# A change to a kernel

A Trainium2 kernel in raw Bass. Each change is traced through the code before it is run; then its result is given, and at the end why.

## The inputs

From the reference program:

~~~python
kernel_name = 'mk_seq_postln_d1_jaxref_r8_0f6d5a'
~~~

The reference program's inputs, by name, type and shape:

~~~text
L0_attn_x: float32 [2, 1024, 512]
L0_attn_Wq: float32 [512, 512]
L0_attn_Wk: float32 [512, 128]
L0_attn_Wv: float32 [512, 128]
L0_attn_Wo: float32 [512, 512]
L0_ffn_gate_w: float32 [16, 512]
L0_ffn_w_gate_up: float32 [16, 256, 512]
L0_ffn_w_down: float32 [16, 512, 128]
L0_ffn_shared_w_gate_up: float32 [1024, 512]
L0_ffn_shared_w_down: float32 [512, 512]
~~~

## The kernel

This version passes the check below. Parts that the changes do not touch are left out, as marked.

~~~python
from contextlib import ExitStack
import concourse.bass as bass
from concourse import mybir
# ... lines 4 to 9 stand in the diff
P = 128
BATCH, SEQ, DIM = 2, 1024, 512
TOKENS = BATCH * SEQ
HEADS, KV_HEADS, HEAD = 32, 8, 16
REP = HEADS // KV_HEADS
PAIRS = HEAD // 2
KC = DIM // P
CHUNK = 512
CHUNKS = TOKENS // CHUNK
KT = SEQ // P
GROUPS = BATCH * KV_HEADS
SETS = HEADS * PAIRS // P
SET_HEADS = P // PAIRS
COLS = 7
SCALE = HEAD ** -0.5
# ... lines 25 to 30 stand in the diff
    for s in sems:
        eng.sem_inc(s, by)
def project_qkv(nc, x_t, w_qkv, cos, sin, ident_dram, q_s, k_s, m_s, values, ident, bound):
    with ExitStack() as c:
        sb = lambda n, s, d=F32: c.enter_context(nc.sbuf_tensor(n, s, d))
        sem = lambda n: c.enter_context(nc.semaphore(n))
# ... lines 37 to 57 left out
        acc = [c.enter_context(nc.psum_tensor(f"acc{j}", [P, CHUNK], F32)) for j in range(COLS)]
        small = c.enter_context(nc.psum_tensor("small", [P, CHUNK], F32))
        w_in, x_in, table_in, ident_in = [sem(f"w_in{j}") for j in range(SETS + 2)], [sem("x_in0"), sem("x_in1")], sem("table_in"), sem("ident_in")
        w_high, w_split, x_high, x_split = sem("w_high"), sem("w_split"), sem("x_high"), sem("x_split")
        projected = sem("projected")
        products, turned = sem("products"), sem("turned")
        high, low, stored = sem("high"), sem("low"), sem("stored")
        squared, summed, normed = sem("squared"), sem("summed"), sem("normed")
        norm_high, norm_low, norm_stored = sem("norm_high"), sem("norm_low"), sem("norm_stored")
        v_copied, v_turned, v_kept = sem("v_copied"), sem("v_turned"), sem("v_kept")
        made = sem("made")
        top_ready, top_turned, top_one, top_spread, top_done = [sem(f"top{j}") for j in range(5)]
        block = c.enter_context(nc.Block())
# ... lines 71 to 197 left out
        def _(pool):
            nc.gpsimd.memset(sum_heads[:], 1.0).then_inc(made, 1)
            pool.wait_ge(made, 2)
            nc.gpsimd.affine_select(out=sum_heads[:], in_=sum_heads[:], compare_op=ALU.is_ge, fill=0.0, base=0,
                                    pattern=[[-PAIRS, 32]], channel_multiplier=1).then_inc(made, 1)
            pool.wait_ge(made, 3)
            nc.gpsimd.affine_select(out=sum_heads[:], in_=sum_heads[:], compare_op=ALU.is_ge, fill=0.0, base=PAIRS - 1,
                                    pattern=[[PAIRS, 32]], channel_multiplier=-1).then_inc(made, 1)
            pool.wait_ge(made, 4)
            for n in range(1, CHUNKS):
                cols = slice(n * CHUNK, (n + 1) * CHUNK)
                pool.wait_ge(x_high, n + 1)
                pool.wait_ge(x_split, n)
                nc.gpsimd.tensor_tensor(x_lo[:, :, cols], xs[n % 2][:], x_hi[:, :, cols], ALU.subtract).then_inc(x_split, 1)
# ... lines 212 to 255 left out
def attend(nc, q_s, k_s, m_s, values, bound, o_s, d_s):
    with ExitStack() as c:
        sb = lambda n, s, d=F32: c.enter_context(nc.sbuf_tensor(n, s, d))
        sem = lambda n: c.enter_context(nc.semaphore(n))
# ... lines 260 to 268 left out
        out_ps = c.enter_context(nc.psum_tensor("out_ps", [P, SEQ], F32))
        loaded = [sem("loaded0"), sem("loaded1")]
        LOADS, STORES = 7, 2 * REP
        cap_made, blank, zero_made, ones_made, v_blank = sem("cap_made"), sem("blank"), sem("zero_made"), sem("ones_made"), sem("v_blank")
        scored, expd, masked = sem("scored"), sem("expd"), sem("masked")
        weighed = sem("weighed")
        v_staged, out_copied, out_stored = sem("v_staged"), sem("out_copied"), [sem("out_stored0"), sem("out_stored1")]
        UNIT = []
# ... lines 277 to 280 left out
        UNITS = len(UNIT)
# ... lines 282 to 308 left out
        block = c.enter_context(nc.Block())
# ... lines 310 to 348 left out
        def _(act):
            def exp_unit(g, u, first=False):
                kt, h, heads = UNIT[u]
                act.wait_ge(scored, g * UNITS + u + 1)
                if h == 0 and not (first and kt < SLOTS):
                    act.wait_ge(weighed, g * KT + kt - SLOTS + 2)
                nc.scalar.activation(prob[kt % SLOTS][:, h:h + heads, kt * P:SEQ], unit_view(ring[u % 3], kt, heads),
                                     ACT.Exp, scale=SCALE).then_inc(expd, 1)
            act.wait_ge(ones_made, 4)
            for u in range(UNITS):
                exp_unit(0, u, first=True)
            with act.Fori(1, GROUPS) as g:
                for u in range(UNITS):
                    exp_unit(g, u)
            for u in range(AHEAD):
                exp_unit(GROUPS, u)
# ... lines 365 to 418 left out
        def _(pe):
# ... lines 420 to 449 left out
            with pe.Fori(0, GROUPS // 2) as i:
                for parity in range(2):
                    g = i * 2 + parity
                    for u in range(AHEAD, UNITS + AHEAD):
                        nxt, v = divmod(u, UNITS)
                        pe.wait_ge(expd, (g + nxt) * UNITS + LAST_IN_SLOT[v] + 1)
                        if u == UNITS:
                            pe.wait_ge(loaded[1 - parity], (i + 1 + parity) * (LOADS * DMA))
# ... lines 458 to 464 stand in the diff
        ps = lambda n: c.enter_context(nc.psum_tensor(f"po_{n}", [P, CHUNK], F32))
        TILES = CHUNK // P
        wo, wo_hi, wo_lo = sb("wo", [P, KC, DIM]), sb("wo_hi", [P, KC, DIM], F32R), sb("wo_lo", [P, KC, DIM], F32R)
        wg, wg_hi, wg_lo = sb("wg", [P, KC, P]), sb("wg_hi", [P, KC, P], F32R), sb("wg_lo", [P, KC, P], F32R)
        den = sb("den", [P, HEADS * TOKENS // P])
        o_c = [sb(f"o_c{p}", [P, KC, CHUNK]) for p in range(2)]
# ... lines 471 to 473 left out
        fresh = sb("fresh", [P, TILES, DIM])
        eps = sb("eps", [P, 1])
        stats = sb("stats", [P, TILES, 6])
        moments = sb("moments", [P, TILES, 2])
# ... lines 478 to 493 stand in the diff
        wo_in, wg_in, den_in, inv_out = sem("wo_in"), sem("wg_in"), sem("den_in"), sem("inv_out")
# ... lines 495 to 509 stand in the diff
            prime(sp, a_split, by=2)
            prime(sp, added, by=TILES + 1)
            sp.dma_start(den[:], d_s.rearrange("h (a b) -> (h a) b", b=den.shape[1])).then_inc(den_in, DMA)
            sp.dma_start(wo[:], w_o.rearrange("(c p) n -> p c n", p=P)).then_inc(wo_in, DMA)
            sp.dma_start(wg[:], w_gate.rearrange("(c p) n -> p c n", p=P)).then_inc(wg_in, DMA)
# ... lines 515 to 522 stand in the diff
                    cols = bass.ds(n * CHUNK, CHUNK)
                    sp.wait_ge(a_split, n + 1)
                    sp.dma_start(o_c[p][:], o_s.rearrange("(c h) d t -> (h d) c t", c=KC)[:, :, cols]).then_inc(o_in[p], DMA)
                    for k in range(KC):
                        heads = P // HEAD
                        sp.dma_start(r_c[p][:, k, :], r_s[k * heads:(k + 1) * heads, cols].unsqueeze(1).to_broadcast(
                            [heads, HEAD, CHUNK])).then_inc(r_in[p], DMA)
# ... lines 530 to 548 stand in the diff
                    pool.wait_ge(o_in[p], (i + 1) * DMA)
                    pool.wait_ge(r_in[p], (i + 1) * (KC * DMA))
                    nc.gpsimd.tensor_tensor(o_c[p][:], o_c[p][:], r_c[p][:], ALU.mult).then_inc(divided, 1)
        @block.scalar
        def _(act):
# ... lines 554 to 559 left out
            with act.Fori(0, CHUNKS // 2) as i:
                for p in range(2):
# ... lines 562 to 565 left out
                    for step in range(TILES + 1):
                        if step < TILES:
                            act.wait_ge(averaged, n * TILES + step + 1)
                            nc.scalar.activation(spread[:, step:step + 1], moments[:, step, 1:2], ACT.Sqrt,
                                                 bias=eps[:, 0:1]).then_inc(rooted, 1)
                        if step >= 1:
                            t = step - 1
                            act.wait_ge(turned, n * TILES + t + 1)
                            nc.scalar.activation(rows[:, bass.ds(n * TILES + t, 1), :], fresh[:, t:t + 1, :], ACT.Copy)
                            nc.scalar.activation(t_hi[:, :, bass.ds(n * CHUNK + t * P, P)],
                                                 turn_ps[t % 2][:].rearrange("p (k t) -> p k t", k=KC),
                                                 ACT.Copy).then_inc(turned_high, 1)
# ... lines 578 to 589 stand in the diff
            prime(dve, turned_low, by=2)
            dve.wait_ge(den_in, DMA)
            nc.vector.reciprocal(den[:], den[:]).then_inc(inverted, 1)
            nc.vector.memset(eps[:], 1e-5).then_inc(eps_made, 1)
# ... lines 594 to 597 left out
            with dve.Fori(0, CHUNKS // 2) as i:
                for p in range(2):
# ... lines 600 to 602 left out
                    for step in range(TILES + 3):
# ... lines 604 to 628 left out
                        if step >= 3:
# ... lines 630 to 632 left out
                            nc.vector.tensor_tensor(t_lo[:, :, cols], turn_ps[t % 2][:].rearrange("p (k t) -> p k t", k=KC),
                                                    t_hi[:, :, cols], ALU.subtract).then_inc(turned_low, 1)
                    dve.wait_ge(logit_back, n + 2)
# ... lines 636 to 670 stand in the diff
            prime(pe, projected, by=TILES + 1)
            pe.wait_ge(w_split, 2)
            with pe.Fori(0, CHUNKS // 2) as i:
                for p in range(2):
                    n = i * 2 + p
                    def turn(t):
                        pe.wait_ge(turned_low, n * TILES + t + 1)
                        pe.wait_ge(normed, n * TILES + t + 1)
                        for k in range(KC):
                            last = nc.tensor.transpose(turn_ps[t % 2][:, k * P:(k + 1) * P],
                                                       fresh[:, t, k * P:(k + 1) * P], ident[:])
                        last.then_inc(turned, 1)
                    for t in range(TILES):
# ... lines 684 to 688 left out
                        for j, (k, a, b) in enumerate(terms):
                            last = nc.tensor.matmul(wo_ps[t][:], a[:, k, t * P:(t + 1) * P], b[:, k, :], start=j == 0,
# ... lines 691 to 700 left out
                    for j, (k, a, b) in enumerate(terms):
                        last = nc.tensor.matmul(logit_ps[:], a[:, k, :], b[:, k, cols], start=j == 0,
# ... lines 703 to 705 left out
                    pe.wait_ge(logit_done, n + 1)
                    for t in range(TILES):
                        last = nc.tensor.transpose(back_ps[:, t * P:(t + 1) * P], logit_t[:, t * P:(t + 1) * P],
# ... lines 709 to 725 stand in the diff
        gu_hi = [sb(f"gu_hi{p}", [P, KC, GU], F32R) for p in range(2)]
# ... lines 727 to 772 stand in the diff
            def high_weights(p, e, pair):
                act.wait_ge(w_in[p], (pair + 1) * (LOADS * DMA))
# ... lines 775 to 781 stand in the diff
                        j = n % 2
                        u = e * CHUNKS + n
                        act.wait_ge(gated, u + 1)
                        act.wait_ge(acted, u + 1)
                        nc.scalar.activation(gate[j][:], gate_ps[j][:], ACT.Silu).then_inc(silued, 1)
                        act.wait_ge(acted, u + 3)
                        act.wait_ge(downed, u * TILES + (CHUNKS - 1) * TILES + 1)
                        nc.scalar.activation(act_hi[j][:], act_f[j][:], ACT.Copy).then_inc(act_high, 1)
# ... lines 790 to 805 stand in the diff
                    nc.gpsimd.tensor_tensor(dn_lo[p][:], w_dn[p][:], dn_hi[p][:], ALU.subtract).then_inc(w_split, 1)
        @block.vector
# ... lines 808 to 844 stand in the diff
            def gate_and_up(p, e, n):
                j = n % 2
                u = e * CHUNKS + n
                if n == 0:
                    pe.wait_ge(w_split, e + 3)
                cols = slice(n * CHUNK, (n + 1) * CHUNK)
                for bank, first, done in ((gate_ps[j], 0, gated), (up_ps[j], INTER, upped)):
# ... lines 852 to 858 stand in the diff
                        last = nc.tensor.matmul(bank[:], a[:, k, first:first + INTER], b[:, k, cols], start=m == 0,
                                                stop=m == len(terms) - 1)
                    last.then_inc(done, 1)
            def down(p, e, n):
                j = n % 2
                u = e * CHUNKS + n
                pe.wait_ge(act_split, u + 1)
                for t in range(TILES):
                    pe.wait_ge(added, u * TILES + t + 1)
                    terms = ((act_hi[j], dn_hi[p]), (act_hi[j], dn_lo[p]), (act_lo[j], dn_hi[p]))
# ... lines 869 to 875 stand in the diff
                        if n + 1 < CHUNKS:
                            gate_and_up(p, e, n + 1)
                        elif not (final and p == 1):
# ... lines 879 to 894 stand in the diff
        with nc.sbuf_tensor("values", [P, TOKENS // P, P], F32) as values:
            project_qkv(nc, ins["x_t"], ins["w_qkv"], ins["cos"], ins["sin"], ins["ident"], q_s, k_s, m_s, values, ident,
# ... lines 897 to 905 stand in the diff
    x = f("L0_attn_x").reshape(TOKENS, DIM)
    w_q = f("L0_attn_Wq").reshape(DIM, SETS, SET_HEADS * PAIRS, 2)
    w_k = f("L0_attn_Wk").reshape(DIM, KV_HEADS * PAIRS, 2)
# ... lines 909 to 914 left out
    gate = np.zeros((DIM, P), np.float32)
# ... lines 916 to 932 left out
    ins = {n: nc.dram_tensor(f"in_{n}", v.shape, mybir.dt.from_np(v.dtype), kind="ExternalInput").ap() for n, v in arrays.items()}
# ... lines 934 to 937 left out
~~~

## The check

Each version is built for the chip and then run in the instruction-level simulator with its race detector on. The run must end, and the outputs must be finite and agree with the reference within bounds. A version can fail by a data race, a semaphore race, a deadlock, NaN or inf, wrong values, a read of memory that it has not written, or a refusal by the build. The simulator fills memory that was never written with NaN and refuses most reads of bytes that still belong to an earlier tile.

## Change 1, to the kernel above

~~~diff
--- before.py
+++ after.py
@@ -4,6 +4,7 @@
 F32 = mybir.dt.float32
 F32R = mybir.dt.float32r
 BF16 = mybir.dt.bfloat16
+I32 = mybir.dt.int32
 ALU = mybir.AluOpType
 ACT = mybir.ActivationFunctionType
 AX = mybir.AxisListType
@@ -25,6 +26,7 @@
 VW = 32
 EXPERTS, INTER = 16, 128
 SHARED = 512 // INTER
+SLOT_TILES = 2 * TOKENS // P + EXPERTS
 LARGEST = 3.4028234663852886e38
 DMA = 16
 def prime(eng, *sems, by=1):
@@ -458,7 +460,7 @@
                         score(parity ^ nxt, v)
                         for kt, half in weigh_after[u]:
                             weigh(parity, g, kt, half)
-def project_out(nc, x, w_o, w_gate, ident, o_s, d_s, r_s, c_s, rows, t_hi, t_lo):
+def project_out(nc, x, w_o, w_gate, ident, o_s, d_s, r_s, x_s, rows, t_hi, t_lo, logits):
     with ExitStack() as c:
         sb = lambda n, s, d=F32: c.enter_context(nc.sbuf_tensor(f"po_{n}", s, d))
         sem = lambda n: c.enter_context(nc.semaphore(f"po_{n}"))
@@ -478,16 +480,6 @@
         spread = sb("spread", [P, TILES])
         scale = sb("scale", [P, TILES])
         logit_t = sb("logit_t", [P, CHUNK])
-        logits = sb("logits", [P, TOKENS // P, EXPERTS])
-        shape = [P, TOKENS // P, EXPERTS]
-        rank = sb("rank", shape)
-        SIZE = TOKENS // P * EXPERTS
-        spare = o_c[0][:].rearrange("p c n -> p (c n)")
-        eq, cand, first, second = [spare[:, j * SIZE:(j + 1) * SIZE].rearrange("p (t e) -> p t e", e=EXPERTS) for j in range(4)]
-        weight = spare[:, 4 * SIZE:5 * SIZE]
-        top, pick, low_top, total, inv_total, w_low = [sb(n, [P, TOKENS // P]) for n in ("top", "pick", "low_top", "total", "inv_total", "w_low")]
-        weight_t = sb("weight_t", [P, 2, P])
-        ones = sb("ones", [SHARED * TOKENS // P, P])
         wo_ps = [ps(f"wo_ps{t}") for t in range(TILES)]
         turn_ps = [ps(f"turn_ps{j}") for j in range(2)]
         logit_ps, back_ps = ps("logit_ps"), ps("back_ps")
@@ -495,15 +487,14 @@
         o_in = [sem(f"o_in{p}") for p in range(2)]
         r_in = [sem(f"r_in{p}") for p in range(2)]
         x_in = [sem(f"x_in{p}") for p in range(2)]
-        inverted, eps_made, ones_made, ranked = sem("inverted"), sem("eps_made"), sem("ones_made"), sem("ranked")
+        inverted, eps_made = sem("inverted"), sem("eps_made")
         w_high, w_split = sem("w_high"), sem("w_split")
         divided, a_high, a_split = sem("divided"), sem("a_high"), sem("a_split")
         projected, added, counted, averaged, rooted, scaled, normed = [
             sem(n) for n in ("projected", "added", "counted", "averaged", "rooted", "scaled", "normed")]
         turned, turned_high, turned_low = sem("turned"), sem("turned_high"), sem("turned_low")
         gated, logit_kept, logit_back, logit_done = sem("gated"), sem("logit_kept"), sem("logit_back"), sem("logit_done")
-        chosen, lowered, exped = sem("chosen"), sem("lowered"), sem("exped")
-        weight_turned, weight_kept, weight_out, ones_out = sem("weight_turned"), sem("weight_kept"), sem("weight_out"), sem("ones_out")
+        rows_out = sem("rows_out")
         block = c.enter_context(nc.Block())
         @block.sync
         def _(sp):
@@ -515,8 +506,6 @@
             sp.wait_ge(inverted, 1)
             sp.dma_start(r_s.rearrange("h (a b) -> (h a) b", b=den.shape[1]), den[:]).then_inc(inv_out, DMA)
             sp.wait_ge(inv_out, DMA)
-            sp.wait_ge(ones_made, 1)
-            sp.dma_start(c_s[0:SHARED, :].rearrange("e (a b) -> (e a) b", b=P), ones[:]).then_inc(ones_out, DMA)
             with sp.Fori(0, CHUNKS // 2) as i:
                 for p in range(2):
                     n = i * 2 + p
@@ -530,19 +519,13 @@
                     sp.wait_ge(added, n * TILES + 1)
                     sp.dma_start(rows[:, bass.ds(n * TILES, TILES), :], x[cols, :].rearrange("(t p) d -> p t d", p=P)
                                  ).then_inc(x_in[p], DMA)
-            sp.wait_ge(weight_kept, 2)
-            for half in range(2):
-                for t in range(TOKENS // P // 2):
-                    tile = half * (TOKENS // P // 2) + t
-                    sp.dma_start(c_s[SHARED:SHARED + EXPERTS, tile * P:(tile + 1) * P],
-                                 weight_t[t * EXPERTS:(t + 1) * EXPERTS, half, :]).then_inc(weight_out, DMA)
-            sp.wait_ge(weight_out, TOKENS // P * DMA)
-            sp.wait_ge(ones_out, DMA)
+            for n in range(CHUNKS):
+                sp.wait_ge(turned_high, (n + 1) * TILES)
+                sp.dma_start(x_s[n * CHUNK:(n + 1) * CHUNK, :].rearrange("(t p) d -> p t d", p=P),
+                             rows[:, n * TILES:(n + 1) * TILES, :]).then_inc(rows_out, DMA)
+            sp.wait_ge(rows_out, CHUNKS * DMA)
         @block.gpsimd
         def _(pool):
-            nc.gpsimd.memset(ones[:], 1.0).then_inc(ones_made, 1)
-            nc.gpsimd.iota(rank[:], pattern=[[0, TOKENS // P], [-1, EXPERTS]], base=EXPERTS, channel_multiplier=0,
-                           allow_small_or_imprecise_dtypes=True).then_inc(ranked, 1)
             with pool.Fori(0, CHUNKS // 2) as i:
                 for p in range(2):
                     n = i * 2 + p
@@ -578,12 +561,6 @@
                     act.wait_ge(gated, n + 1)
                     act.wait_ge(logit_back, n + 1)
                     nc.scalar.activation(logit_t[:], logit_ps[:], ACT.Copy).then_inc(logit_kept, 1)
-            act.wait_ge(lowered, 1)
-            nc.scalar.activation(logits[:], logits[:], ACT.Exp).then_inc(exped, 1)
-            act.wait_ge(weight_turned, 2)
-            nc.scalar.activation(weight_t[:], back_ps[:, 0:2 * P].rearrange("p (a t) -> p a t", a=2), ACT.Copy
-                                 ).then_inc(weight_kept, 2)
-            act.wait_ge(weight_kept, 2)
         @block.vector
         def _(dve):
             prime(dve, logit_done)
@@ -636,35 +613,6 @@
                     nc.vector.tensor_copy(logits[:, bass.ds(n * TILES, TILES), :],
                                           back_ps[:].rearrange("p (t e) -> p t e", e=P)[:, :, 0:EXPERTS]
                                           ).then_inc(logit_done, 1)
-            wide = lambda v: v[:].unsqueeze(2).to_broadcast(shape)
-            done = 0
-            def step(made):
-                nonlocal done
-                done += 1
-                made.then_inc(chosen, 1)
-                dve.wait_ge(chosen, done)
-            def pick_largest(value, best, hot):
-                step(nc.vector.tensor_reduce(best[:], value[:], AX.X, ALU.max))
-                step(nc.vector.tensor_tensor(eq[:], value[:], wide(best), ALU.is_equal))
-                step(nc.vector.tensor_tensor(cand[:], eq[:], rank[:], ALU.mult))
-                step(nc.vector.tensor_reduce(pick[:], cand[:], AX.X, ALU.max))
-                step(nc.vector.tensor_tensor(hot[:], cand[:], wide(pick), ALU.is_equal))
-            dve.wait_ge(logit_done, CHUNKS + 1)
-            dve.wait_ge(ranked, 1)
-            step(nc.vector.tensor_reduce(top[:], logits[:], AX.X, ALU.max))
-            nc.vector.tensor_tensor(logits[:], logits[:], wide(top), ALU.subtract).then_inc(lowered, 1)
-            dve.wait_ge(exped, 1)
-            pick_largest(logits, top, first)
-            step(nc.vector.tensor_scalar(eq[:], first[:], 2.0, None, ALU.mult))
-            step(nc.vector.tensor_tensor(logits[:], logits[:], eq[:], ALU.subtract))
-            pick_largest(logits, low_top, second)
-            step(nc.vector.tensor_tensor(total[:], top[:], low_top[:], ALU.add))
-            step(nc.vector.reciprocal(inv_total[:], total[:]))
-            step(nc.vector.tensor_tensor(w_low[:], low_top[:], inv_total[:], ALU.mult))
-            step(nc.vector.tensor_tensor(eq[:], first[:], wide(inv_total), ALU.mult))
-            step(nc.vector.tensor_tensor(cand[:], second[:], wide(w_low), ALU.mult))
-            step(nc.vector.tensor_tensor(weight[:].rearrange("p (t e) -> p t e", e=EXPERTS), eq[:], cand[:], ALU.add))
-        STEPS = 1 + 5 + 2 + 5 + 6
         @block.tensor
         def _(pe):
             prime(pe, logit_back)
@@ -709,17 +657,12 @@
                                                    ident[:])
                     last.then_inc(logit_back, 1)
             pe.wait_ge(logit_done, CHUNKS + 1)
-            pe.wait_ge(chosen, STEPS)
-            for half in range(2):
-                nc.tensor.transpose(back_ps[:, half * P:(half + 1) * P], weight[:, half * P:(half + 1) * P],
-                                    ident[:]).then_inc(weight_turned, 1)
-def feed_forward(nc, w_gate_up, w_down, c_s, rows, t_hi, t_lo, out):
+def shared_expert(nc, w_gate_up, w_down, rows, t_hi, t_lo):
     with ExitStack() as c:
         sb = lambda n, s, d=F32: c.enter_context(nc.sbuf_tensor(f"ff_{n}", s, d))
         sem = lambda n: c.enter_context(nc.semaphore(f"ff_{n}"))
         ps = lambda n: c.enter_context(nc.psum_tensor(f"ff_{n}", [P, CHUNK], F32))
         TILES = CHUNK // P
-        ALL = SHARED + EXPERTS
         GU = 2 * INTER
         w_gu = [sb(f"w_gu{p}", [P, KC, GU]) for p in range(2)]
         w_dn = [sb(f"w_dn{p}", [P, DIM]) for p in range(2)]
@@ -727,46 +670,30 @@
         gu_lo = [sb(f"gu_lo{p}", [P, KC, GU], F32R) for p in range(2)]
         dn_hi = [sb(f"dn_hi{p}", [P, DIM], F32R) for p in range(2)]
         dn_lo = [sb(f"dn_lo{p}", [P, DIM], F32R) for p in range(2)]
-        coef = [sb(f"coef{p}", [P, TOKENS]) for p in range(2)]
         gate = [sb(f"gate{j}", [P, CHUNK]) for j in range(2)]
-        up = [sb(f"up{j}", [P, CHUNK]) for j in range(2)]
         act_f = [sb(f"act_f{j}", [P, CHUNK]) for j in range(2)]
         act_hi = [sb(f"act_hi{j}", [P, CHUNK], F32R) for j in range(2)]
         act_lo = [sb(f"act_lo{j}", [P, CHUNK], F32R) for j in range(2)]
-        eps = sb("eps", [P, 1])
-        stats = sb("stats", [P, TOKENS // P, 6])
-        moments = sb("moments", [P, TOKENS // P, 2])
-        spread, scale = sb("spread", [P, TOKENS // P]), sb("scale", [P, TOKENS // P])
         gate_ps = [ps(f"gate_ps{j}") for j in range(2)]
         up_ps = [ps(f"up_ps{j}") for j in range(2)]
         y_ps = [ps(f"y_ps{t}") for t in range(TILES)]
         w_in = [sem(f"w_in{p}") for p in range(2)]
         w_high, w_split = sem("w_high"), sem("w_split")
-        gated, upped, silued, weighted = sem("gated"), sem("upped"), sem("silued"), sem("weighted")
+        gated, upped, silued = sem("gated"), sem("upped"), sem("silued")
         acted, act_high, act_split = sem("acted"), sem("act_high"), sem("act_split")
         downed, added = sem("downed"), sem("added")
-        eps_made, counted, averaged, rooted, scaled, normed = [
-            sem(n) for n in ("eps_made", "counted", "averaged", "rooted", "scaled", "normed")]
-        stored = sem("stored")
-        LOADS = 3
+        LOADS = 2
         block = c.enter_context(nc.Block())
         @block.sync
         def _(sp):
             prime(sp, w_split, by=2)
-            prime(sp, weighted, by=CHUNKS + 1)
-            with sp.Fori(0, ALL // 2) as i:
+            with sp.Fori(0, SHARED // 2) as i:
                 for p in range(2):
                     e = i * 2 + p
                     sp.wait_ge(w_split, e + 1)
                     sp.dma_start(w_gu[p][:], w_gate_up[bass.ds(e, 1)].rearrange("e (k p) n -> p (e k) n", p=P)
                                  ).then_inc(w_in[p], DMA)
                     sp.dma_start(w_dn[p][:], w_down[bass.ds(e, 1)].rearrange("e p n -> p (e n)")).then_inc(w_in[p], DMA)
-                    sp.wait_ge(weighted, e * CHUNKS + 1)
-                    sp.dma_start(coef[p][:], c_s[bass.ds(e, 1), :].to_broadcast([P, TOKENS])).then_inc(w_in[p], DMA)
-            for t in range(TOKENS // P):
-                sp.wait_ge(normed, t + 1)
-                sp.dma_start(out[t * P:(t + 1) * P, :], rows[:, t, :]).then_inc(stored, DMA)
-            sp.wait_ge(stored, TOKENS // P * DMA)
         @block.scalar
         def _(act):
             prime(act, silued, by=2)
@@ -775,7 +702,7 @@
                 act.wait_ge(downed, e * (CHUNKS * TILES) + 1)
                 nc.scalar.activation(gu_hi[p][:], w_gu[p][:], ACT.Copy)
                 nc.scalar.activation(dn_hi[p][:], w_dn[p][:], ACT.Copy).then_inc(w_high, 1)
-            def pair_of_experts(i, final=False):
+            def pair_of_parts(i, final=False):
                 for p in range(2):
                     e = i * 2 + p
                     for n in range(CHUNKS):
@@ -790,16 +717,12 @@
                         if n == 1 and not (final and p == 1):
                             high_weights(1 - p, e + 1, i + p)
             high_weights(0, 0, 0)
-            with act.Fori(0, ALL // 2 - 1) as i:
-                pair_of_experts(i)
-            pair_of_experts(ALL // 2 - 1, final=True)
-            act.wait_ge(eps_made, 1)
-            act.wait_ge(averaged, TOKENS // P)
-            nc.scalar.activation(spread[:], moments[:, :, 1], ACT.Sqrt, bias=eps[:, 0:1]).then_inc(rooted, 1)
+            with act.Fori(0, SHARED // 2 - 1) as i:
+                pair_of_parts(i)
+            pair_of_parts(SHARED // 2 - 1, final=True)
         @block.gpsimd
         def _(pool):
-            nc.gpsimd.memset(eps[:], 1e-5).then_inc(eps_made, 1)
-            with pool.Fori(0, ALL // 2) as i:
+            with pool.Fori(0, SHARED // 2) as i:
                 for p in range(2):
                     pool.wait_ge(w_high, i * 2 + p + 1)
                     nc.gpsimd.tensor_tensor(gu_lo[p][:], w_gu[p][:], gu_hi[p][:], ALU.subtract)
@@ -808,37 +731,21 @@
         def _(dve):
             prime(dve, acted, by=2)
             prime(dve, added, by=TILES)
-            with dve.Fori(0, ALL // 2) as i:
+            with dve.Fori(0, SHARED // 2) as i:
                 for p in range(2):
                     for n in range(CHUNKS):
                         j = n % 2
                         u = (i * 2 + p) * CHUNKS + n
-                        if n == 0:
-                            dve.wait_ge(w_in[p], (i + 1) * (LOADS * DMA))
                         dve.wait_ge(upped, u + 1)
-                        nc.vector.tensor_tensor(up[j][:], up_ps[j][:], coef[p][:, n * CHUNK:(n + 1) * CHUNK], ALU.mult
-                                                ).then_inc(weighted, 1)
-                        dve.wait_ge(weighted, u + CHUNKS + 2)
                         dve.wait_ge(silued, u + 3)
-                        nc.vector.tensor_tensor(act_f[j][:], up[j][:], gate[j][:], ALU.mult).then_inc(acted, 1)
+                        nc.vector.tensor_tensor(act_f[j][:], up_ps[j][:], gate[j][:], ALU.mult).then_inc(acted, 1)
                         dve.wait_ge(act_high, u + 1)
                         nc.vector.tensor_tensor(act_lo[j][:], act_f[j][:], act_hi[j][:], ALU.subtract).then_inc(act_split, 1)
                         for t in range(TILES):
                             row = rows[:, n * TILES + t, :]
                             dve.wait_ge(downed, u * TILES + t + 2 + CHUNKS * TILES)
                             nc.vector.tensor_tensor(row, row, y_ps[t][:], ALU.add).then_inc(added, 1)
-            dve.wait_ge(added, ALL * CHUNKS * TILES + TILES)
-            for t in range(TOKENS // P):
-                nc.vector.bn_stats(stats[:, t, :], rows[:, t, :]).then_inc(counted, 1)
-            for t in range(TOKENS // P):
-                dve.wait_ge(counted, t + 1)
-                nc.vector.bn_aggr(moments[:, t, :], stats[:, t, :]).then_inc(averaged, 1)
-            dve.wait_ge(rooted, 1)
-            nc.vector.reciprocal(scale[:], spread[:]).then_inc(scaled, 1)
-            dve.wait_ge(scaled, 1)
-            for t in range(TOKENS // P):
-                nc.vector.tensor_scalar(rows[:, t, :], rows[:, t, :], moments[:, t, 0:1], scale[:, t:t + 1],
-                                        ALU.subtract, ALU.mult).then_inc(normed, 1)
+            dve.wait_ge(added, SHARED * CHUNKS * TILES + TILES)
         @block.tensor
         def _(pe):
             prime(pe, downed, by=CHUNKS * TILES + 1)
@@ -852,7 +759,7 @@
                     if done is gated:
                         pe.wait_ge(silued, u + 1)
                     else:
-                        pe.wait_ge(weighted, u + CHUNKS)
+                        pe.wait_ge(acted, u + 1)
                     terms = [(k, a, b) for k in range(KC) for a, b in
                              ((gu_hi[p], t_hi), (gu_hi[p], t_lo), (gu_lo[p], t_hi))]
                     for m, (k, a, b) in enumerate(terms):
@@ -869,7 +776,7 @@
                     for m, (a, b) in enumerate(terms):
                         last = nc.tensor.matmul(y_ps[t][:], a[:, t * P:(t + 1) * P], b[:], start=m == 0, stop=m == 2)
                     last.then_inc(downed, 1)
-            def pair_of_experts(i, final=False):
+            def pair_of_parts(i, final=False):
                 for p in range(2):
                     e = i * 2 + p
                     for n in range(CHUNKS):
@@ -879,16 +786,313 @@
                             gate_and_up(1 - p, e + 1, 0)
                         down(p, e, n)
             gate_and_up(0, 0, 0)
-            with pe.Fori(0, ALL // 2 - 1) as i:
-                pair_of_experts(i)
-            pair_of_experts(ALL // 2 - 1, final=True)
+            with pe.Fori(0, SHARED // 2 - 1) as i:
+                pair_of_parts(i)
+            pair_of_parts(SHARED // 2 - 1, final=True)
+def route(nc, logits, slots, weights, table, owner):
+    with ExitStack() as c:
+        T = TOKENS // P
+        TE = [P, T, EXPERTS]
+        sb = lambda n, s, d=F32: c.enter_context(nc.sbuf_tensor(f"ro_{n}", s, d))
+        sem = lambda n: c.enter_context(nc.semaphore(f"ro_{n}"))
+        order, eq, cand, first, second, place = [sb(n, TE) for n in ("order", "eq", "cand", "first", "second", "place")]
+        mask = sb("mask", TE, BF16)
+        top, pick, low_top, total, inv_total = [sb(n, [P, T]) for n in ("top", "pick", "low_top", "total", "inv_total")]
+        earlier, every = sb("earlier", [P, P], BF16), sb("every", [P, P], BF16)
+        limits = sb("limits", [P, EXPERTS, T])
+        before = sb("before", [P, EXPERTS, EXPERTS])
+        over, shift = sb("over", [P, EXPERTS, T]), sb("shift", [P, EXPERTS, EXPERTS])
+        tiles, start, end, base = [sb(n, [P, EXPERTS]) for n in ("tiles", "start", "end", "base")]
+        tile_no = sb("tile_no", [P, SLOT_TILES, EXPERTS])
+        past = sb("past", [P, SLOT_TILES, EXPERTS])
+        owner_f = sb("owner_f", [P, SLOT_TILES])
+        slot_f, tile_f, lane_f = [sb(n, [P, 2 * T]) for n in ("slot_f", "tile_f", "lane_f")]
+        tile_i = sb("tile_i", [P, 2 * T], I32)
+        lane_no, slot_tile = sb("lane_no", [P, 1, P]), sb("slot_tile", [P, 1, SLOT_TILES])
+        token, token_tile = sb("token", [P, 1]), sb("token_tile", [P, 2, T])
+        in_lane = sb("in_lane", [P, 2 * T, P], BF16)
+        in_tile = sb("in_tile", [P, 2 * T, SLOT_TILES])
+        by_token = sb("by_token", [P, 2 * T, 2, SLOT_TILES], BF16)
+        high_id = sb("high_id", [P, SLOT_TILES])
+        rank_ps = c.enter_context(nc.psum_tensor("ro_rank_ps", [P, T, EXPERTS], F32))
+        count_ps = c.enter_context(nc.psum_tensor("ro_count_ps", [P, EXPERTS], F32))
+        table_ps = c.enter_context(nc.psum_tensor("ro_table_ps", [P, 2, SLOT_TILES], F32))
+        made, lowered, exped, chosen = sem("made"), sem("lowered"), sem("exped"), sem("chosen")
+        masked, ranked, spread, tabled = sem("masked"), sem("ranked"), sem("spread"), sem("tabled")
+        block = c.enter_context(nc.Block())
+        @block.gpsimd
+        def _(pool):
+            CONSTANTS = 0
+            def make(made_by):
+                nonlocal CONSTANTS
+                CONSTANTS += 1
+                made_by.then_inc(made, 1)
+                pool.wait_ge(made, CONSTANTS)
+            def count_up(tile, pattern, base=0, lanes=0):
+                make(nc.gpsimd.iota(tile[:], pattern=pattern, base=base, channel_multiplier=lanes,
+                                    allow_small_or_imprecise_dtypes=True))
+            count_up(order, [[0, T], [-1, EXPERTS]], base=EXPERTS)
+            for ones in (every, earlier, before):
+                make(nc.gpsimd.memset(ones[:], 1.0))
+            make(nc.gpsimd.affine_select(out=earlier[:], in_=earlier[:], compare_op=ALU.is_ge, fill=0.0, base=-1,
+                                         pattern=[[1, P]], channel_multiplier=-1))
+            make(nc.gpsimd.affine_select(out=before[:], in_=before[:], compare_op=ALU.is_ge, fill=0.0, base=-1,
+                                         pattern=[[1, EXPERTS], [-1, EXPERTS]], channel_multiplier=0))
+            count_up(limits, [[0, EXPERTS], [P, T]])
+            count_up(tile_no, [[1, SLOT_TILES], [0, EXPERTS]])
+            count_up(lane_no, [[0, 1], [1, P]])
+            count_up(slot_tile, [[0, 1], [1, SLOT_TILES]])
+            count_up(token, [[0, 1]], lanes=1)
+            count_up(token_tile, [[0, 2], [1, T]])
+        CONSTANTS = 12
+        @block.scalar
+        def _(act):
+            act.wait_ge(lowered, 1)
+            nc.scalar.activation(logits[:], logits[:], ACT.Exp).then_inc(exped, 1)
+        @block.vector
+        def _(dve):
+            done = 0
+            def step(made_by):
+                nonlocal done
+                done += 1
+                made_by.then_inc(chosen, 1)
+                dve.wait_ge(chosen, done)
+            tt, reduce = nc.vector.tensor_tensor, nc.vector.tensor_reduce
+            wide = lambda v, shape=TE: v.unsqueeze(2).to_broadcast(shape)
+            tall = lambda v, shape=TE: v.unsqueeze(1).to_broadcast(shape)
+            def pick_largest(value, best, hot):
+                step(reduce(best[:], value[:], AX.X, ALU.max))
+                step(tt(eq[:], value[:], wide(best[:]), ALU.is_equal))
+                step(tt(cand[:], eq[:], order[:], ALU.mult))
+                step(reduce(pick[:], cand[:], AX.X, ALU.max))
+                step(tt(hot[:], cand[:], wide(pick[:]), ALU.is_equal))
+            dve.wait_ge(made, CONSTANTS)
+            step(reduce(top[:], logits[:], AX.X, ALU.max))
+            tt(logits[:], logits[:], wide(top[:]), ALU.subtract).then_inc(lowered, 1)
+            dve.wait_ge(exped, 1)
+            pick_largest(logits, top, first)
+            step(nc.vector.tensor_scalar(eq[:], first[:], 2.0, None, ALU.mult))
+            step(tt(logits[:], logits[:], eq[:], ALU.subtract))
+            pick_largest(logits, low_top, second)
+            tt(mask[:], first[:], second[:], ALU.add).then_inc(masked, 1)
+            step(tt(total[:], top[:], low_top[:], ALU.add))
+            step(nc.vector.reciprocal(inv_total[:], total[:]))
+            step(tt(weights[:, 0, :], top[:], inv_total[:], ALU.mult))
+            step(tt(weights[:, 1, :], low_top[:], inv_total[:], ALU.mult))
+            dve.wait_ge(ranked, 2)
+            step(tt(over[:], wide(count_ps[:], over.shape), limits[:], ALU.is_gt))
+            step(reduce(tiles[:], over[:], AX.X, ALU.add))
+            step(tt(shift[:], tall(tiles[:], shift.shape), before[:], ALU.mult))
+            step(reduce(start[:], shift[:], AX.X, ALU.add))
+            step(nc.vector.tensor_scalar(base[:], start[:], float(P), None, ALU.mult))
+            step(tt(place[:], rank_ps[:], tall(base[:]), ALU.add))
+            for choice, hot in enumerate((first, second)):
+                step(tt(cand[:], hot[:], place[:], ALU.mult))
+                step(reduce(slot_f[:, choice * T:(choice + 1) * T], cand[:], AX.X, ALU.add))
+            step(nc.vector.tensor_copy(slots[:], slot_f[:]))
+            step(nc.vector.tensor_scalar(tile_i[:], slots[:], 7, None, ALU.arith_shift_right))
+            step(nc.vector.tensor_copy(tile_f[:], tile_i[:]))
+            step(nc.vector.tensor_scalar(lane_f[:], tile_f[:], float(-P), None, ALU.mult))
+            step(tt(lane_f[:], lane_f[:], slot_f[:], ALU.add))
+            step(tt(in_tile[:], tall(slot_tile[:, 0, :], in_tile.shape), wide(tile_f[:], in_tile.shape), ALU.is_equal))
+            step(tt(in_lane[:], tall(lane_no[:, 0, :], in_lane.shape), wide(lane_f[:], in_lane.shape), ALU.is_equal))
+            step(nc.vector.tensor_scalar(by_token[:, :, 0, :], in_tile[:], token[:, 0:1], None, ALU.mult))
+            tt(by_token[:, :, 1, :], in_tile[:], wide(token_tile[:].rearrange("p c t -> p (c t)"), in_tile.shape), ALU.mult
+               ).then_inc(spread, 1)
+            step(tt(end[:], start[:], tiles[:], ALU.add))
+            step(tt(past[:], tile_no[:], tall(end[:], past.shape), ALU.is_ge))
+            step(reduce(owner_f[:], past[:], AX.X, ALU.add))
+            step(nc.vector.tensor_scalar(owner_f[:], owner_f[:], float(EXPERTS - 1), None, ALU.min))
+            step(nc.vector.tensor_copy(owner[:], owner_f[:]))
+            dve.wait_ge(tabled, 1)
+            step(nc.vector.tensor_scalar(high_id[:], table_ps[:, 1, :], float(P), None, ALU.mult))
+            step(tt(high_id[:], high_id[:], table_ps[:, 0, :], ALU.add))
+            step(nc.vector.tensor_copy(table[:], high_id[:]))
+        @block.tensor
+        def _(pe):
+            pe.wait_ge(made, CONSTANTS)
+            pe.wait_ge(masked, 1)
+            nc.tensor.matmul(rank_ps[:].rearrange("p t e -> p (t e)"), earlier[:], mask[:].rearrange("p t e -> p (t e)"),
+                             start=True, stop=False)
+            for back in range(1, T):
+                last = nc.tensor.matmul(rank_ps[:, back:, :].rearrange("p t e -> p (t e)"), every[:],
+                                        mask[:, 0:T - back, :].rearrange("p t e -> p (t e)"), start=False,
+                                        stop=back == T - 1)
+            last.then_inc(ranked, 1)
+            for t in range(T):
+                last = nc.tensor.matmul(count_ps[:], every[:], mask[:, t, :], start=t == 0, stop=t == T - 1)
+            last.then_inc(ranked, 1)
+            pe.wait_ge(spread, 1)
+            for t in range(2 * T):
+                last = nc.tensor.matmul(table_ps[:].rearrange("p a n -> p (a n)"), in_lane[:, t, :],
+                                        by_token[:, t].rearrange("p a n -> p (a n)"), start=t == 0, stop=t == 2 * T - 1)
+            last.then_inc(tabled, 1)
+def experts(nc, w_gate_up, w_down, ident, x_s, y_s, rows, slots, weights, table, owner, out):
+    with ExitStack() as c:
+        T = TOKENS // P
+        DEPTH = 4
+        sb = lambda n, s, d=F32: c.enter_context(nc.sbuf_tensor(f"ex_{n}", s, d))
+        sem = lambda n: c.enter_context(nc.semaphore(f"ex_{n}"))
+        ps = lambda n, w: c.enter_context(nc.psum_tensor(f"ex_{n}", [P, w], F32))
+        w_gu = sb("w_gu", [P, EXPERTS, KC, 2 * INTER])
+        w_dn = sb("w_dn", [P, EXPERTS, DIM])
+        x_g = [sb(f"x_g{j}", [P, DIM]) for j in range(DEPTH)]
+        x_t = [sb(f"x_t{j}", [P, KC, P]) for j in range(2)]
+        gate = [sb(f"gate{j}", [P, INTER]) for j in range(2)]
+        acts = [sb(f"acts{j}", [P, INTER]) for j in range(2)]
+        acts_t = [sb(f"acts_t{j}", [P, P]) for j in range(2)]
+        y = [sb(f"y{j}", [P, DIM]) for j in range(DEPTH)]
+        y_g = [sb(f"y_g{j}", [P, DIM]) for j in range(2 * DEPTH)]
+        eps = sb("eps", [P, 1])
+        stats, moments = sb("stats", [P, T, 6]), sb("moments", [P, T, 2])
+        spread, scale = sb("spread", [P, T]), sb("scale", [P, T])
+        x_ps = [ps(f"x_ps{j}", DIM) for j in range(2)]
+        gu_ps = [ps(f"gu_ps{j}", CHUNK) for j in range(2)]
+        t_ps = [ps(f"t_ps{j}", CHUNK) for j in range(2)]
+        y_ps = [ps(f"y_ps{j}", DIM) for j in range(2)]
+        w_in = sem("w_in")
+        gathered = [sem(f"gathered{j}") for j in range(DEPTH)]
+        stored = [sem(f"stored{j}") for j in range(DEPTH)]
+        turned, kept, gated, silued, acted = [sem(n) for n in ("turned", "kept", "gated", "silued", "acted")]
+        act_turned, act_kept, downed, y_kept = [sem(n) for n in ("act_turned", "act_kept", "downed", "y_kept")]
+        returned = [sem(f"returned{j}") for j in range(2 * DEPTH)]
+        summed, eps_made, counted, averaged, rooted, scaled, normed = [
+            sem(n) for n in ("summed", "eps_made", "counted", "averaged", "rooted", "scaled", "normed")]
+        finished = sem("finished")
+        block = c.enter_context(nc.Block())
+        @block.sync
+        def _(sp):
+            prime(sp, *stored)
+            for e in range(EXPERTS):
+                sp.dma_start(w_gu[:, e], w_gate_up[SHARED + e].rearrange("(k p) n -> p k n", p=P)).then_inc(w_in, DMA)
+                sp.dma_start(w_dn[:, e], w_down[SHARED + e]).then_inc(w_in, DMA)
+            with sp.Fori(0, SLOT_TILES // DEPTH) as i:
+                for j in range(DEPTH):
+                    tile = i * DEPTH + j
+                    sp.wait_ge(y_kept, tile + 3)
+                    sp.dma_start(y_s[bass.ds(tile * P, P), :], y[j][:]).then_inc(stored[j], DMA)
+            for t in range(T):
+                sp.wait_ge(normed, t + 1)
+                sp.dma_start(out[t * P:(t + 1) * P, :], rows[:, t, :]).then_inc(finished, DMA)
+            sp.wait_ge(finished, T * DMA)
+        @block.gpsimd
+        def _(pool):
+            nc.gpsimd.memset(eps[:], 1e-5).then_inc(eps_made, 1)
+            for tile in range(SLOT_TILES):
+                if tile >= DEPTH:
+                    pool.wait_ge(turned, tile - DEPTH + 1)
+                nc.gpsimd.indirect_dma_start(x_g[tile % DEPTH][:], None, x_s[:], bass.IndirectOffsetOnAxis(
+                    ap=table[:, tile:tile + 1], axis=0)).then_inc(gathered[tile % DEPTH], DMA)
+            for j in range(DEPTH):
+                pool.wait_ge(stored[j], SLOT_TILES // DEPTH * DMA + 1)
+            for t in range(T):
+                for choice in range(2):
+                    n = 2 * t + choice
+                    if n >= 2 * DEPTH:
+                        pool.wait_ge(summed, n - 2 * DEPTH + 1)
+                    at = choice * T + t
+                    nc.gpsimd.indirect_dma_start(y_g[n % (2 * DEPTH)][:], None, y_s[:], bass.IndirectOffsetOnAxis(
+                        ap=slots[:, at:at + 1], axis=0)).then_inc(returned[n % (2 * DEPTH)], DMA)
+        @block.scalar
+        def _(act):
+            prime(act, kept, by=2)
+            with act.Fori(0, SLOT_TILES // DEPTH) as i:
+                for j in range(DEPTH):
+                    tile = i * DEPTH + j
+                    b = j % 2
+                    act.wait_ge(turned, tile + 1)
+                    act.wait_ge(gated, tile + 1)
+                    nc.scalar.activation(x_t[b][:], x_ps[b][:].rearrange("p (k t) -> p k t", k=KC), ACT.Copy).then_inc(kept, 1)
+                    act.wait_ge(gated, tile + 3)
+                    act.wait_ge(acted, tile + 1)
+                    nc.scalar.activation(gate[b][:], gu_ps[b][:, 0:INTER], ACT.Silu).then_inc(silued, 1)
+            act.wait_ge(eps_made, 1)
+            act.wait_ge(averaged, T)
+            nc.scalar.activation(spread[:], moments[:, :, 1], ACT.Sqrt, bias=eps[:, 0:1]).then_inc(rooted, 1)
+        @block.vector
+        def _(dve):
+            prime(dve, acted, y_kept, act_kept, by=2)
+            with dve.Fori(0, SLOT_TILES // DEPTH) as i:
+                for j in range(DEPTH):
+                    tile = i * DEPTH + j
+                    b = j % 2
+                    dve.wait_ge(silued, tile + 1)
+                    dve.wait_ge(act_turned, tile + 1)
+                    nc.vector.tensor_tensor(acts[b][:], gu_ps[b][:, INTER:2 * INTER], gate[b][:], ALU.mult).then_inc(acted, 1)
+                    dve.wait_ge(act_turned, tile + 3)
+                    dve.wait_ge(downed, tile + 1)
+                    nc.vector.tensor_copy(acts_t[b][:], t_ps[b][:, 0:P]).then_inc(act_kept, 1)
+                    dve.wait_ge(downed, tile + 3)
+                    dve.wait_ge(stored[j], i * DMA + 1)
+                    nc.vector.tensor_copy(y[j][:], y_ps[b][:]).then_inc(y_kept, 1)
+            for t in range(T):
+                for choice in range(2):
+                    n = 2 * t + choice
+                    dve.wait_ge(returned[n % (2 * DEPTH)], (n // (2 * DEPTH) + 1) * DMA)
+                    if choice:
+                        dve.wait_ge(summed, n)
+                    nc.vector.scalar_tensor_tensor(rows[:, t, :], y_g[n % (2 * DEPTH)][:], weights[:, choice, t:t + 1],
+                                                   rows[:, t, :], ALU.mult, ALU.add).then_inc(summed, 1)
+                dve.wait_ge(summed, 2 * t + 2)
+                nc.vector.bn_stats(stats[:, t, :], rows[:, t, :]).then_inc(counted, 1)
+            for t in range(T):
+                dve.wait_ge(counted, t + 1)
+                nc.vector.bn_aggr(moments[:, t, :], stats[:, t, :]).then_inc(averaged, 1)
+            dve.wait_ge(rooted, 1)
+            nc.vector.reciprocal(scale[:], spread[:]).then_inc(scaled, 1)
+            dve.wait_ge(scaled, 1)
+            for t in range(T):
+                nc.vector.tensor_scalar(rows[:, t, :], rows[:, t, :], moments[:, t, 0:1], scale[:, t:t + 1],
+                                        ALU.subtract, ALU.mult).then_inc(normed, 1)
+        @block.tensor
+        def _(pe):
+            prime(pe, gated, act_turned, downed, by=2)
+            def turn(j, tile, i):
+                pe.wait_ge(gathered[j], (i + 1) * DMA)
+                pe.wait_ge(kept, tile + 1)
+                for k in range(KC):
+                    last = nc.tensor.transpose(x_ps[j % 2][:, k * P:(k + 1) * P], x_g[j][:, k * P:(k + 1) * P], ident[:])
+                last.then_inc(turned, 1)
+            def turn_acts(b, tile):
+                pe.wait_ge(acted, tile + 3)
+                pe.wait_ge(act_kept, tile + 1)
+                nc.tensor.transpose(t_ps[b][:, 0:P], acts[b][:], ident[:]).then_inc(act_turned, 1)
+            def gate_and_up(b, tile, e):
+                pe.wait_ge(kept, tile + 3)
+                pe.wait_ge(acted, tile + 1)
+                for k in range(KC):
+                    last = nc.tensor.matmul(gu_ps[b][:, 0:2 * INTER], x_t[b][:, k, :],
+                                            w_gu[:, bass.ds(e, 1), k, :].rearrange("p e n -> p (e n)"), start=k == 0,
+                                            stop=k == KC - 1)
+                last.then_inc(gated, 1)
+            def down(b, tile, e):
+                pe.wait_ge(act_kept, tile + 3)
+                pe.wait_ge(y_kept, tile + 1)
+                nc.tensor.matmul(y_ps[b][:], acts_t[b][:], w_dn[:, bass.ds(e, 1), :].rearrange("p e n -> p (e n)"),
+                                 start=True, stop=True).then_inc(downed, 1)
+            def owner_of(tile):
+                return pe.value_load(owner[0:1, bass.ds(tile, 1)], min_val=0, max_val=EXPERTS - 1)
+            def group(i, final=False):
+                for j in range(DEPTH):
+                    tile = i * DEPTH + j
+                    e = owner_of(tile)
+                    gate_and_up(j % 2, tile, e)
+                    if not (final and j == DEPTH - 1):
+                        turn((j + 1) % DEPTH, tile + 1, i + (j + 1) // DEPTH)
+                    turn_acts(j % 2, tile)
+                    down(j % 2, tile, e)
+            pe.wait_ge(w_in, 2 * EXPERTS * DMA)
+            turn(0, 0, 0)
+            with pe.Fori(0, SLOT_TILES // DEPTH - 1) as i:
+                group(i)
+            group(SLOT_TILES // DEPTH - 1, final=True)
 def layer(nc, ins, out):
     with ExitStack() as c:
         dram = lambda n, *s: nc.dram_tensor(n, s, F32).ap()
         q_s, k_s = dram("q_scratch", HEADS, 2, HEAD, TOKENS), dram("k_scratch", KV_HEADS, 2, HEAD, TOKENS)
         m_s = dram("m_scratch", HEADS, 2, TOKENS)
         o_s, d_s, r_s = dram("o_scratch", HEADS, HEAD, TOKENS), dram("d_scratch", HEADS, TOKENS), dram("r_scratch", HEADS, TOKENS)
-        c_s = dram("c_scratch", SHARED + EXPERTS, TOKENS)
+        x_s, y_s = dram("x_scratch", TOKENS, DIM), dram("y_scratch", SLOT_TILES * P, DIM)
         sb = lambda n, s, d=F32: c.enter_context(nc.sbuf_tensor(n, s, d))
         ident = sb("ident", [P, P])
         bound = sb("bound", [P, 1])
@@ -897,9 +1101,16 @@
                         bound)
             attend(nc, q_s, k_s, m_s, values, bound, o_s, d_s)
         rows = sb("rows", [P, TOKENS // P, DIM])
-        t_hi, t_lo = sb("t_hi", [P, KC, TOKENS], F32R), sb("t_lo", [P, KC, TOKENS], F32R)
-        project_out(nc, ins["x"], ins["w_o"], ins["w_gate"], ident, o_s, d_s, r_s, c_s, rows, t_hi, t_lo)
-        feed_forward(nc, ins["w_gate_up"], ins["w_down"], c_s, rows, t_hi, t_lo, out)
+        logits = sb("logits", [P, TOKENS // P, EXPERTS])
+        slots = sb("slots", [P, 2 * TOKENS // P], I32)
+        weights = sb("weights", [P, 2, TOKENS // P])
+        table = sb("table", [P, SLOT_TILES], I32)
+        owner = sb("owner", [P, SLOT_TILES], I32)
+        with nc.sbuf_tensor("t_hi", [P, KC, TOKENS], F32R) as t_hi, nc.sbuf_tensor("t_lo", [P, KC, TOKENS], F32R) as t_lo:
+            project_out(nc, ins["x"], ins["w_o"], ins["w_gate"], ident, o_s, d_s, r_s, x_s, rows, t_hi, t_lo, logits)
+            route(nc, logits, slots, weights, table, owner)
+            shared_expert(nc, ins["w_gate_up"], ins["w_down"], rows, t_hi, t_lo)
+        experts(nc, ins["w_gate_up"], ins["w_down"], ident, x_s, y_s, rows, slots, weights, table, owner, out)
 def arrange(a):
     import numpy as np
     f = lambda n: np.asarray(a[n])
~~~

### Trace

1. The hunks, in order.
   - An `I32` alias and `SLOT_TILES = 2*2048/128 + 16 = 48`.
   - `project_out` loses the top-2 choice and the `c_s` stores, gains stores of `rows` to `x_s`, and takes `logits` as an argument.
   - `feed_forward` becomes `shared_expert`: 4 parts, no `coef`, `up` or `weighted`, `LOADS = 2`, no final norm.
   - `route` is new: ranks, slots, `table`, `owner`, with PSUM `rank_ps`, `count_ps`, `table_ps`.
   - `experts` is new: gathers, per-tile matmuls with runtime weights, gathers back, norm.
   - `layer` scopes `t_hi` and `t_lo`, and adds the scratch and index tensors.

2. `project_out`, removed waits. The waits on `ones_out`, `weight_out`, `ranked`, `exped`, `weight_turned` and `chosen` leave together with their increments. The tensor engine's `pe.wait_ge(logit_done, CHUNKS + 1)` remains: one prime plus four chunks give 5, met.

3. Stores of `rows`. The SP waits `turned_high >= (n + 1) * TILES`: 4, 8, 12, 16. Each tile's ACT pair writes `rows`, then `t_hi` with `.then_inc(turned_high, 1)`. Is the `rows` write covered by the increment on the next instruction? The Trainium skill's PSUM page calls the ScalarE queue strict FIFO and its engine-attached updates completion signals, so the later copy's increment follows the earlier one. Whether the left-out lines prime `turned_high` is not printed; `t_hi` is never reused, so nothing printed needs a prime. The load of x into the same `rows` precedes the ACT write through `averaged`. `rows_out` is waited only at its total, 4*16, so shared DMA increments are harmless.

4. `shared_expert`. Was `weighted` properly replaced? For unit u, `up_ps[u%2]` needs unit u-2's multiply; `acted` is primed 2 and stands at u+1 then, exactly the new `pe.wait_ge(acted, u + 1)`. At u=0 and 1 the prime suffices; at u=15 it asks 16, reached after unit 13. The multiply reads `up_ps` and `gate` after `upped >= u+1` and `silued >= u+3`, both the unit's own. One PSUM input, legal. `w_in` grows 32 per pair, matching `LOADS = 2`. The last `added` is 4*4*4+4 = 68, matched by the wait. `Fori(0, 1)` then the final pair covers parts 0 to 3.

5. `route` constants. Calls to `make`: order, three memsets (4), two selects (6), limits, tile_no, lane_no, slot_tile, token, token_tile: 12, equal to `CONSTANTS = 12`. Each waits before the next, so Pool hazards between cores are covered. `earlier` keeps m-k-1 >= 0, so m>k; `before` keeps e' < e.

6. Choice. `order` runs 16..1, so a picked `cand` is nonzero and unique. `first` is subtracted twice, dropping 1 to -1, then `second` is chosen. Each dependent DVE operation goes through `step`, which waits. The `Exp` on ACT is bracketed by `lowered` and `exped`.

7. Rank matmuls. The first, with `start=True`, covers all 256 columns; `back` = 1..15 adds `mask[:, 0:T-back]` into tiles back..15. Tile 5 gets tiles 4..0 plus the strict lower part: right. Could `count_ps`'s start clear bits that `rank_ps` still needs, if both lie in one bank? The rank group is already issued in full and only bits are cleared, not data, so no sum is lost. DVE reads after `ranked >= 2`; `table_ps` writes follow `spread`, after which DVE reads no PSUM until `tabled`. No bank conflict in any layout. The last `stop` covers only tile 15; the PSUM page says `last_mm` has no observable effect.

8. Slots. ceil(count/128) summed over experts is at most 47, below 48. `place` stays under 6144, exact in fp32. `slots >> 7` is an int shift with an integer immediate. bf16 holds token 0..127 and tile 0..15 exactly; each (lane, tile) receives at most one token, so `128*tile + token` is exact and unused lanes give row 0. `owner` is clamped to 15. Every id is in range.

9. Is the tile's DVE write of `by_token` second half ordered for the tensor engine? It carries `.then_inc(spread, 1)` itself; the first half and `in_lane` were waited for by `step`. Ordered.

10. `experts` gathers. For tile 4, the Pool waits `turned >= 1`: `x_g[0]` consumed. For tile 47, `turned >= 44`. The tensor engine waits `gathered[j] >= (i+1)*16`; a second gather on one semaphore is never in flight before the first is consumed. The turns number 1+47 = 48, the final one being skipped.

11. Steady state at tile 6 (b=0): `gate_and_up` waits `kept >= 9` (prime 2 plus 7, own copy) and `acted >= 7` (tile 4's multiply). ACT copies `x_ps` after `gated >= 7` (tile 4), Silu after `gated >= 9`. DVE multiply waits `silued >= 7`, `act_turned >= 7`; `turn_acts` waits `acted >= 9`; DVE copies after `act_turned >= 9`; `down` waits `act_kept >= 9`, `y_kept >= 7`; DVE stores `y` after `downed >= 9`. `turn(7)` needs tile 5's copy, `kept >= 8`, and its own gather, `gathered[3] >= 32`. No cycle. ACT and DVE share the `gu_ps` bank but are ordered by `silued`.

12. `y[j]` reuse. `stored[j] >= i*16 + 1`: prime plus i stores. The next store is issued only after this very DVE copy, so partial increments cannot meet the wait. The Pool then waits 12*16+1 on all four before reading `y_s`; every row of the 6144 was written, padding included, with finite values.

13. Return. n=8 waits `summed >= 1`, freeing `y_g[0]`; `returned` asks (n//8+1)*16. Choice 1 waits `summed >= n`, so its reread of `rows` is ordered. `at = choice*T + t` matches `slot_f` and `weights`. The statistics wait 2t+2.

14. Runtime weights. `value_load(owner[0:1, ...])` reads bytes that `route` wrote, bounds 0..15; `w_gu` is ready after 2*16*16 = 512. fp32 outputs of 256 and 512 columns fit one bank, and eight banks are used.

15. Space in `experts`, per partition: 64+32 KiB weights, 32 KiB `rows`, 8+4+3+8+16 KiB buffers, about 170 KiB. `t_hi` and `t_lo` are freed first. Far from the limit.

16. Weighing. No fault was followed to a failure. The riskiest access is the gather from `y_s` by `slots`, closed by `pool.wait_ge(stored[j], SLOT_TILES // DEPTH * DMA + 1)`. What remains open is builder behaviour around the integer shift, the register loads and the partial `stop`. A pass is the likely result.

Verdict before the run: it passes the check (chance of passing: 77 in 100).

### Result

The version passed the check.

## Why change 1 passed

A near version read memory that it had not written, or went out of bounds:

~~~text
RuntimeError: Attempt to read data for sbuf tensor ex_y0 (id: 145) accessed memory that's potentially conflicting with
  - ff_act_hi1 (line 662, 
~~~

From that version to this one:

~~~diff
--- before.py
+++ after.py
@@ -970,5 +970,5 @@
                 for j in range(DEPTH):
                     tile = i * DEPTH + j
-                    sp.wait_ge(y_kept, tile + 1)
+                    sp.wait_ge(y_kept, tile + 3)
                     sp.dma_start(y_s[bass.ds(tile * P, P), :], y[j][:]).then_inc(stored[j], DMA)
             for t in range(T):
@@ -996,4 +996,5 @@
         @block.scalar
         def _(act):
+            prime(act, kept, by=2)
             with act.Fori(0, SLOT_TILES // DEPTH) as i:
                 for j in range(DEPTH):
@@ -1049,6 +1050,5 @@
             def turn(j, tile, i):
                 pe.wait_ge(gathered[j], (i + 1) * DMA)
-                if not (isinstance(tile, int) and tile < 2):
-                    pe.wait_ge(kept, tile - 1)
+                pe.wait_ge(kept, tile + 1)
                 for k in range(KC):
                     last = nc.tensor.transpose(x_ps[j % 2][:, k * P:(k + 1) * P], x_g[j][:, k * P:(k + 1) * P], ident[:])
@@ -1059,5 +1059,5 @@
                 nc.tensor.transpose(t_ps[b][:, 0:P], acts[b][:], ident[:]).then_inc(act_turned, 1)
             def gate_and_up(b, tile, e):
-                pe.wait_ge(kept, tile + 1)
+                pe.wait_ge(kept, tile + 3)
                 pe.wait_ge(acted, tile + 1)
                 for k in range(KC):
~~~

The riskiest place is the store of a finished tile. The DVE primes the count with `prime(dve, acted, y_kept, act_kept, by=2)`, so that `pe.wait_ge(y_kept, tile + 1)` in `down` passes for the first two tiles. That prime is not a written `y`. The SP's `sp.wait_ge(y_kept, tile + 3)` allows for it: tile 0 needs 3, the prime plus its own copy `tensor_copy(y[j][:], y_ps[b][:])`, and tile 47 needs 50 = 2 + 48.

In the near version the line was `sp.wait_ge(y_kept, tile + 1)`. Tile 0 asked 1 and tile 1 asked 2; the prime alone met both, so the stores could read `y[0]` and `y[1]` before any copy. The message names `ex_y0`, whose bytes had belonged to `ff_act_hi1`.

The other hunks add a prime of 2 to `kept` and raise its waits by 2, so the order they ask for is unchanged.

The gathers from `y_s` are held by `pool.wait_ge(stored[j], SLOT_TILES // DEPTH * DMA + 1)`, 193 = 12 stores of 16 plus one prime.

The rule, from the code and confirmed by the message: a consumer that waits for its data on a primed semaphore must wait for the prime plus its own producer's increment. How the near version would act on a chip is not run.

The trace in hindsight. The forecast was right. Steps 11 and 12 carry the case, but only partly: step 12's "issued only after this very DVE copy" is true, yet the line that makes it so, `sp.wait_ge(y_kept, tile + 3)`, is never quoted or counted against the prime of 2. Step 16 instead names the gather from `y_s` as the riskiest access, one link after the place where the near version broke. Step 3 left the priming of `turned_high` open, as those lines are left out. The pass settles for build and simulator the doubts of step 16: the integer shift, the register loads and the partial `stop`; it settles nothing about the chip.

To carry over. Where a semaphore is primed to let a producer run ahead and a second engine also waits on it for data, check that the data wait counts the prime plus the item's own increment, starting with the first item.
